# A change to a kernel

A Trainium2 kernel in raw Bass. Each change is traced through the code before it is run; then its result is given, and at the end why.

## The inputs

From the reference program:

~~~python
kernel_name = 'mk_adaln_ffn_d1_seqx_r2_c54201'
_drawn_inputs = setup_inputs
def setup_inputs(seed: int=0):
    np.random.seed(seed)
    _w = jnp.asarray
    def _rec_inputs():
        import jax
        import jax.numpy as jnp
        _rk = jax.random.key(seed)
        x = -0.000125 + 0.9999 * jax.random.normal(jax.random.fold_in(_rk, 1), (8, 512, 1024), jnp.float32)
        _lenS = 512 - jax.random.randint(jax.random.fold_in(_rk, 7), (8,), 0, max(1, 512 // 4) + 1, jnp.int32)
        _lenS2 = 512 - jax.random.randint(jax.random.fold_in(_rk, 8), (8,), 0, max(1, 512 // 4) + 1, jnp.int32)
        cond_2048 = 0.000782532 + 0.100527 * jax.random.normal(jax.random.fold_in(_rk, 11), (8, 1024), jnp.float32)
        return (x, cond_2048)
    x, cond_2048 = _rec_inputs()
    def _L0_cond_setup():
        import jax, jax.numpy as jnp
        import numpy as np
        key = jax.random.key(seed)
        k1, k2, k3 = jax.random.split(key, 3)
        B, L, D, K = (4, 2048, 1024, 4)
        x = jax.random.normal(k1, (B, L, D), dtype=jnp.float32)
        w = jax.random.normal(k2, (K, 1, D), dtype=jnp.float32) * 0.1
        b = jax.random.normal(k3, (D,), dtype=jnp.float32) * 0.1
        return {'x': x, 'w': w, 'b': b}
    _L0_cond_all = _L0_cond_setup()
    _L0_cond_in = {k: v for k, v in _L0_cond_all.items() if k in ('b',)}
    del _L0_cond_all
    def _L0_ffn_setup():
        import jax, jax.numpy as jnp
        import numpy as np
        B, S, H, E = (2, 2048, 1024, 8)
        key = jax.random.key(seed)
        k1, k2, k3 = jax.random.split(key, 3)
        x = jax.random.normal(k1, (B, S, H), dtype=jnp.float32)
        w_router = jax.random.normal(k2, (E, H), dtype=jnp.float32) * (1.0 / np.sqrt(H))
        w_experts = jax.random.normal(k3, (E, H, H), dtype=jnp.float32) * (1.0 / np.sqrt(H))
        return {'x': x, 'w_router': w_router, 'w_experts': w_experts}
    _L0_ffn_all = _L0_ffn_setup()
    _L0_ffn_in = {k: v for k, v in _L0_ffn_all.items() if k in ('w_router', 'w_experts')}
    del _L0_ffn_all
    return {'x': x, 'cond_2048': cond_2048, 'L0_cond_b': _L0_cond_in['b'], 'L0_ffn_w_router': _L0_ffn_in['w_router'], 'L0_ffn_w_experts': _L0_ffn_in['w_experts']}
def setup_inputs(seed=0):
    import zlib
    import numpy as np
    out = dict(_drawn_inputs(seed))
    spreads = {}
    factors = {}
    for name, (base, spread) in spreads.items():
        noise = np.random.default_rng([zlib.crc32(name.encode()), seed]).standard_normal(out[name].shape)
        drawn = base * np.exp(spread * noise) if base else spread * noise
        out[name] = jnp.asarray(drawn.astype(out[name].dtype))
    for name, factor in factors.items():
        out[name] = (out[name] * factor).astype(out[name].dtype)
    return out
~~~

## The kernel

This version passes the check below. Parts that the changes do not touch are left out, as marked.

~~~python
from contextlib import ExitStack
import numpy as np
import concourse.bass as bass
from concourse import mybir
ALU = mybir.AluOpType
ACT = mybir.ActivationFunctionType
AX = mybir.AxisListType
F32 = mybir.dt.float32
F32R = mybir.dt.float32r
BF16 = mybir.dt.bfloat16
I32 = mybir.dt.int32
U32 = mybir.dt.uint32
P = 128
BATCH, SEQ, H, TAPS, EXPERTS = 8, 512, 1024, 8, 8
TOKENS = BATCH * SEQ
HC = H // P
GROUP = 2
GROUPS = BATCH // GROUP
GT = GROUP * SEQ
TPG = GT // P
TILES = TOKENS // P
HALF = 512
QUARTER = H // 4
PIECE = QUARTER // HC
NO_TOKEN = 2 * TOKENS
ROW = H + 16
HI, LO = 0, 1
PHASES = TAPS
CH = 8
SETS = H // CH
STEPS = SEQ // PHASES
SIDE = PHASES * CH
USED = SIDE - CH
LOGITS = PHASES * EXPERTS
PACK = 8
PACKS = SETS // PACK
X_RING = 8
DOUBLED = PACKS
PER_BANK = HALF // SIDE - 1
BANKS = -(-SETS // PER_BANK)
CONV_BANKS = 6
MOST_BANKS = BANKS - 4
Y_BANK = BANKS - 3
def bank_sets(n):
    return range(n * PER_BANK, min((n + 1) * PER_BANK, SETS))
ENDS = sorted({(k + 1) * PACK for k in range(PACKS)} | {bank_sets(n)[-1] + 1 for n in range(BANKS)})
def on_second_queue(n):
    return n % 2 == 1 and PACKS + X_RING <= n < GROUPS * PACKS
def sets_done(g, s):
    return g * len(ENDS) + ENDS.index(s) + 1
def pack_done(n):
    return sets_done(n // PACKS, (n % PACKS + 1) * PACK)
LAST = GROUPS - 1
FIRST = 3
MOST_SLOTS = FIRST + (TOKENS - P + EXPERTS * (P - 1)) // P
RING = 2
W_AT = [30, 34, 38, 42, 46, 50, 58, 62]
Y_AT = 54
ROUNDS = -(-(MOST_SLOTS - FIRST) // RING)
SLOTS = FIRST + ROUNDS * RING + 3
C_ONES = 0
C_FIRST = C_ONES + EXPERTS
C_BASE = C_FIRST + EXPERTS
C_EXPERT = C_BASE + EXPERTS
C_NTH = C_EXPERT + EXPERTS
C_SPLIT = C_NTH + EXPERTS
C_ZERO = C_SPLIT + TILES
C_SLOT = C_ZERO + EXPERTS
C_TOKEN = C_SLOT + SLOTS
N_CONST = C_TOKEN + TILES
N_FACTORS = CH + SETS * (PHASES + EXPERTS)
FACTOR_PACKS = [(0, 1), (1, 2), (2, 4), (4, 8), (8, PACKS)]
START_SETS = PACK // 2
START_MATMULS = 24
def constants():
# ... lines 76 to 84 left out
    tile = np.arange(TILES)
    c[:, C_TOKEN:C_TOKEN + TILES] = tile // TPG * GT + tile % TPG + PHASES * p[:, None]
    before = np.concatenate([np.triu(np.ones((P, P), np.float32), 1), np.ones((P, P), np.float32)], 1)
    c[:, N_CONST:] = np.ascontiguousarray(before.view(np.uint16)[:, 1::2]).view(np.float32)
    return c
def phase_of(row):
    return (row + 1) % PHASES
def lay_out_x(x):
    v = x.reshape(GROUPS, GROUP, STEPS, PHASES, PACKS, PACK, CH)
    v = v[:, :, :, [phase_of(r) for r in range(PHASES)]]
    cur = v.transpose(0, 4, 3, 6, 5, 1, 2)
    single = np.ascontiguousarray(cur).reshape(GROUPS * PACKS, SIDE, PACK * P)
    cur = cur.reshape(GROUPS * PACKS, PHASES, CH, PACK, GROUP, STEPS)
    both = np.ones((DOUBLED, 2, PHASES, CH, PACK, GROUP, STEPS), x.dtype)
    for n in range(DOUBLED):
        both[n, 1 - n % 2] = cur[n]
        both[n, n % 2, :PHASES - 1, :, :, :, 1:] = cur[n, :PHASES - 1, :, :, :, :-1]
        both[n, n % 2, :PHASES - 1, :, :, :, 0] = 0.0
    return both.reshape(DOUBLED, P, PACK * P), single[DOUBLED:]
def lay_out_taps(w, b):
    out = np.zeros((2, PHASES, CH, PACKS, PACK, PHASES), w.dtype)
    v = w.reshape(TAPS, PACKS, PACK, CH)
    for row in range(PHASES):
        r = phase_of(row)
        for j in range(PHASES):
            if j >= r:
                out[0, row, :, :, :, j] = v[TAPS - 1 - (j - r)].transpose(2, 0, 1)
            elif row < PHASES - 1:
                out[1, row, :, :, :, j] = v[r - j - 1].transpose(2, 0, 1)
    out[1, PHASES - 1] = b.reshape(PACKS, PACK, CH).transpose(2, 0, 1)[..., None]
    sides = np.empty_like(out)
    for n in range(PACKS):
        sides[1 - n % 2, :, :, n] = out[0, :, :, n]
        sides[n % 2, :, :, n] = out[1, :, :, n]
    return sides.reshape(P, SETS, PHASES)
def lay_out_factors(w, b, router):
    v = router.reshape(EXPERTS, SETS, CH).transpose(2, 1, 0)
    v = np.broadcast_to(v, (P // CH, CH, SETS, EXPERTS)).reshape(P, SETS, EXPERTS)
    both = np.concatenate([lay_out_taps(w, b), v], 2).reshape(P, SETS * (PHASES + EXPERTS))
    delta = np.arange(P)[:, None] % CH == np.arange(CH)
    return np.concatenate([delta.astype(w.dtype), both], 1)
def build(nc, x_both, x_t, x_rows, factors_t, experts, consts, out):
    ctx = ExitStack()
    with ctx:
        def sb(name, shape, dt=F32):
            return ctx.enter_context(nc.sbuf_tensor(name, shape, dt))
        def over(name, shape, at, dt=F32):
            return nc.alloc_sbuf_tensor_at(name, shape, dt, offset=at)
        def sem(name):
            return ctx.enter_context(nc.semaphore(name))
        y_sorted = nc.dram_tensor("y_sorted", [EXPERTS * TOKENS, ROW], F32, kind="Internal").ap()
        KB = 1024
        w_at = -(-nc.sbuf_base // 32) * 32
        w_sb = sb("w_sb", [P, HC, 2, H], F32R)
        raw_at = w_at + 64 * KB
        w_first = sb("w_first", [P, HC, H])
        row_bytes = 4 * TPG * ROW
        rows_at = raw_at + 32 * KB
        rows = [sb(f"rows{k}", [P, TPG, ROW]) for k in range(2)]
        x_at = rows_at + 2 * row_bytes
        xs = sb("xs", [P, X_RING, PACK, P])
        assert nc.sbuf_base == x_at + 4 * X_RING * PACK * P
        mats = over("mats", [P, SETS, SIDE + LOGITS], w_at)
        factors = over("factors", [P, N_FACTORS], raw_at)
        delta = factors[:, 0:CH]
        factor = factors[:, CH:].rearrange("p (s n) -> p s n", n=PHASES + EXPERTS)
        w_raw = [over(f"w_raw{k}", [P, HC, H], rows_at + k * row_bytes) for k in range(2)]
        y_cols = [over(f"y_cols{k}", [P, HC, P], raw_at + (8 + 4 * k) * KB) for k in range(RING)]
        x_row = over("x_row", [P, RING, H], raw_at + 24 * KB)
        cmp = over("cmp", [P, 3, SLOTS, EXPERTS], x_at)
        assert 32 * KB <= row_bytes
        ys = [over("ys0", [P, 2, HC, P], raw_at, F32R), over("ys1", [P, 2, HC, P], x_at + 8 * KB, F32R)]
        cst = sb("cst", [P, N_CONST + P])
        before = cst[:, N_CONST:].bitcast(BF16)
        empty = sb("empty", [P, ROW - H], I32)
        warm = sb("warm", [P, 2])
        zeros = sb("zeros", [P, P], BF16)
        part = sb("part", [P, LOGITS, BANKS])
        y_blk = [sb("y_blk0", [P, 4, HC, PIECE]), over("y_blk1", [P, 4, HC, PIECE], raw_at + 16 * KB)]
        most = sb("most", [P, LOGITS])
        logits = sb("logits", [P, TPG, EXPERTS])
        top = sb("top", [P, TPG])
        pick = sb("pick", [P, TPG, EXPERTS])
        chosen = sb("chosen", [P, TPG, EXPERTS], BF16)
        place = sb("place", [P, TPG + 1, EXPERTS])
        pos = sb("pos", [P, TPG])
        pos_i = sb("pos_i", [P, GROUPS, TPG], I32)
        per = sb("per", [P, 14, EXPERTS])
        tab = sb("tab", [P, 3, SLOTS])
        one = sb("one", [P, 8])
        tab_i = sb("tab_i", [P, 3, SLOTS], I32)
        load_f = sb("load_f", [P, EXPERTS])
        load_i = sb("load_i", [P, EXPERTS + 1], I32)
        one_i = sb("one_i", [P, 8], I32)
        lead_i = sb("lead_i", [P, FIRST], I32)
        ids_all = sb("ids_all", [P, SLOTS, 2])
        idx = sb("idx", [P, RING], I32)
        def const(at, n=EXPERTS):
            return cst[:, at:at + n]
        ps = ctx.enter_context(nc.psum_tensor("ps", [P, 8, HALF], F32))
        out_banks = [4, 0]
        out_ps = [ps[:, b:b + 2, :].rearrange("p a n -> p (a n)") for b in out_banks]
        def conv_bank(n):
            return ps[:, n % CONV_BANKS, :]
        def rank_ps(g):
            return ps[:, 6 + g % 2, 0:(TPG + 1) * EXPERTS].rearrange("p (t e) -> p t e", t=TPG + 1)
        const_in = sem("const_in")
        factors_in = [sem(f"factors_in{k}") for k in range(len(FACTOR_PACKS))]
        warm_zero = sem("warm_zero")
        mats_ready = sem("mats_ready")
        empty_ready = sem("empty_ready")
        empty_out = sem("empty_out")
        ids_put = sem("ids_put")
        x_start = sem("x_start")
        x_in = [sem(f"x_in{s}") for s in range(X_RING)]
        doubled = sem("doubled")
        conv_mm = sem("conv_mm")
        conv_out = sem("conv_out")
        part_out = sem("part_out")
        most_sum = sem("most_sum")
        logit_sum = sem("logit_sum")
        chosen_ready = sem("chosen_ready")
        ranked = sem("ranked")
        pos_ready = sem("pos_ready")
        y_out = [sem(f"y_out{n}") for n in range(2)]
        route_step = sem("route_step")
        lead_known = sem("lead_known")
        rows_ready = sem("rows_ready")
        table_ready = sem("table_ready")
        first_in = [sem(f"first_in{c}") for c in range(HC)]
        raw_in = [[sem(f"raw_in{k}_{c}") for c in range(HC)] for k in range(2)]
        w_hi = sem("w_hi")
        w_split = sem("w_split")
        y_got = [sem(f"y_got{k}") for k in range(RING)]
        idx_ready = sem("idx_ready")
        dma_allowed = sem("dma_allowed")
        x_got = [sem(f"x_got{k}") for k in range(RING)]
        y_blocks = sem("y_blocks")
        ys_hi = sem("ys_hi")
        ys_lo = sem("ys_lo")
        gemm_chunk = sem("gemm_chunk")
        res_done = sem("res_done")
        row_out = [sem(f"row_out{k}") for k in range(RING)]
        Y_GOT = 5 * 16
        def load_y(queue, row, k, column):
            src = y_sorted[bass.ds(row, P), :]
            pieces = src[:, 0:H].rearrange("(t i) (q f) -> i q t f", t=4, q=4)
            for q in range(4):
                queue.dma_start(y_blk[k][32 * q:32 * q + 32, :, :, :].rearrange("p t m f -> p t (m f)"),
                                pieces[:, q]).then_inc(y_got[k], 16)
            queue.dma_start(column.rearrange("p s n -> p (s n)"), src[:, H:H + 2]).then_inc(y_got[k], 16)
        block = ctx.enter_context(nc.Block(no_gpsimd_drain=True))
        def load_x(queue, n):
            s = n % X_RING
            if n >= X_RING:
                queue.wait_ge(conv_mm, pack_done(n - X_RING))
            if n < DOUBLED:
                queue.dma_start(xs[:, s, :, :].rearrange("p c t -> p (c t)"), x_both[n]).then_inc(x_in[s], 16)
            else:
                side = (1 - n % 2) * SIDE
                queue.dma_start(xs[side:side + SIDE, s, :, :].rearrange("p c t -> p (c t)"), x_t[n - DOUBLED]).then_inc(x_in[s], 16)
        def load_factors(queue, k):
            a, b = FACTOR_PACKS[k]
            cols = slice(0 if k == 0 else CH + a * PACK * (PHASES + EXPERTS), CH + b * PACK * (PHASES + EXPERTS))
            queue.dma_start(factors[:, cols], factors_t[:, cols]).then_inc(factors_in[k], 16)
        @block.sync
        def _(sp):
            def lead_row(n):
                return sp.value_load(lead_i[0:1, n:n + 1], min_val=0, max_val=EXPERTS * TOKENS - P)
            def chunk(e, c):
                return experts[bass.ds(e, 1), :, c, :].rearrange("e p f -> (e p) f")
            def load_lead_slot(t):
                sp.wait_ge(lead_known, t + 1)
                row = lead_row(t)
                sp.wait_ge(y_out[t % 2], (t // 2 + 1) * TPG * 16)
                load_y(sp, row, t % RING, ids_all[:, t:t + 1, :])
            def load_slot(t, k):
                row = sp.value_load(tab_i[0:1, 0, bass.ds(t, 1)], min_val=0, max_val=EXPERTS * TOKENS - P)
                load_y(sp, row, k, ids_all[:, bass.ds(t, 1), :])
            def replace_raw(t, loads):
                new = sp.value_load(tab_i[0:1, 2, bass.ds(t, 1)], min_val=0, max_val=2)
                for k in range(2):
                    with sp.If(new == k + 1):
                        nth = sp.value_load(tab_i[0:1, 1, bass.ds(t, 1)], min_val=1, max_val=EXPERTS - 1)
                        with sp.If(nth < loads - 1):
                            e = sp.value_load(load_i[0:1, bass.ds(nth + 1, 1)], min_val=0, max_val=EXPERTS - 1)
                            for c in range(HC):
                                sp.wait_ge(w_split, nth * HC + (c + 1))
                                sp.dma_start(w_raw[k][:, c, :], chunk(e, c)).then_inc(raw_in[k][c], 16)
            load_factors(sp, 0)
# ... lines 275 to 283 left out
            load_factors(sp, 4)
            for n in range(6, GROUPS * PACKS):
                if n == W_AT[0]:
                    sp.wait_ge(lead_known, 1)
# ... lines 288 to 300 left out
            sp.wait_ge(rows_ready, 1)
            sp.wait_ge(y_out[1], 2 * TPG * 16)
            for t in range(FIRST, FIRST + RING):
                sp.wait_ge(y_blocks, t - 1)
# ... lines 305 to 307 left out
            def load_raw(k):
                with sp.If(k < loads):
                    e = sp.value_load(load_i[0:1, k:k + 1], min_val=0, max_val=EXPERTS - 1)
                    for c in range(HC):
                        sp.dma_start(w_raw[k][:, c, :], chunk(e, c)).then_inc(raw_in[k][c], 16)
            def load_behind(t, k):
                sp.wait_ge(y_blocks, t + 2)
                load_slot(t + 3, (FIRST + k + 1) % RING)
# ... lines 316 to 331 left out
        def _(act):
# ... lines 333 to 341 left out
            def evict(g, b):
                n = g * BANKS + b
                if b == 0 and g >= 2:
                    act.wait_ge(y_out[g % 2], TPG * 16)
                if b == 0 and g >= 1:
                    act.wait_ge(most_sum, g)
                    act.wait_ge(logit_sum, g)
                sets = bank_sets(b)
                act.wait_ge(conv_mm, sets_done(g, sets[-1] + 1))
                m = len(sets)
                to = rows[g % 2][:, :, sets[0] * CH:(sets[0] + m) * CH].rearrange("p j (c i) -> p j c i", i=CH)
                nc.scalar.copy(part[:, :, b], conv_bank(n)[:, PER_BANK * SIDE:]).then_inc(part_out, 1)
                nc.scalar.copy(to, conv_bank(n)[:, 0:m * SIDE].rearrange("p (c j i) -> p j c i", j=PHASES, i=CH)).then_inc(conv_out, 1)
                for passed in range(g * PACKS, (g + 1) * PACKS):
                    if sets[0] < (passed % PACKS + 1) * PACK <= sets[-1] + 1 and on_second_queue(passed + X_RING):
                        load_x(act, passed + X_RING)
            def high(c, raw, arrived, count):
                act.wait_ge(arrived, count)
                nc.scalar.copy(w_sb[:, c, HI, :], raw[:, c, :]).then_inc(w_hi, 1)
            def high_y(t, k):
                act.wait_ge(y_blocks, t + 1)
                nc.scalar.copy(ys[k][:, HI, :, :].rearrange("p c s -> p (c s)"),
                               y_cols[k][:, :, :].rearrange("p c s -> p (c s)")).then_inc(ys_hi, 1)
            def high_w(t):
                new = act.value_load(tab_i[0:1, 2, bass.ds(t, 1)], min_val=0, max_val=2)
                for k in range(2):
                    with act.If(new == k + 1):
                        nth = act.value_load(tab_i[0:1, 1, bass.ds(t, 1)], min_val=1, max_val=EXPERTS - 1)
                        for c in range(HC):
                            act.wait_ge(gemm_chunk, (t - 1) * HC + (c + 1))
                            high(c, w_raw[k], raw_in[k][c], nth * 8 + 8 * (1 - k))
            for g in range(LAST):
                for b in range(BANKS):
                    evict(g, b)
            ready = [c for c in range(HC)]
            for b in range(BANKS):
                if b == Y_BANK:
                    act.wait_ge(w_split, 2)
                    high_y(0, 0)
                evict(LAST, b)
                while ready and 2 * PACK * (ready[0] + 1) <= bank_sets(b)[-1] + 1:
                    act.wait_ge(conv_mm, sets_done(LAST, 2 * PACK * (ready[0] + 1)))
                    c = ready.pop(0)
                    high(c, w_first, first_in[c], 16)
            high_y(1, 1)
            act.wait_ge(gemm_chunk, HC)
            high_y(2, 0)
            high_y(FIRST, FIRST % RING)
# ... lines 390 to 399 left out
        def _(dve):
            V = nc.vector
            V.memset(zeros[:, :], 0.0).then_inc(warm_zero, 1)
            V.memset(warm[:, :], 0.0).then_inc(warm_zero, 1)
            def build_mats(first, n):
                sets = slice(first, first + n)
                shape = [P, n, PHASES, CH]
                spread = factor[:, sets, 0:PHASES].unsqueeze(3).to_broadcast(shape)
                V.tensor_tensor(mats[:, sets, 0:SIDE].rearrange("p c (j i) -> p c j i", i=CH), spread,
                                delta.unsqueeze(1).unsqueeze(1).to_broadcast(shape), ALU.mult)
                V.tensor_tensor(mats[:, sets, SIDE:].rearrange("p c (j e) -> p c j e", e=EXPERTS), spread,
                                factor[:, sets, PHASES:].unsqueeze(2).to_broadcast(shape), ALU.mult).then_inc(mats_ready, 1)
            def double(n):
                s = n % X_RING
                dve.wait_ge(x_in[s], (n // X_RING + 1) * 16)
                new, old = (1 - n % 2) * SIDE, n % 2 * SIDE
                V.tensor_copy(xs[old:old + USED, s, :, :].rearrange("p c (b t) -> p (c b) t", b=GROUP)[:, :, 1:],
                              xs[new:new + USED, s, :, :].rearrange("p c (b t) -> p (c b) t", b=GROUP)[:, :, :STEPS - 1]
                              ).then_inc(doubled, 1)
            steps = [0]
            def step(ins):
                steps[0] += 1
                ins.then_inc(route_step, 1)
                dve.wait_ge(route_step, steps[0])
            def sum_most(g):
                dve.wait_ge(part_out, g * BANKS + MOST_BANKS)
                V.tensor_reduce(most[:, :], part[:, :, 0:MOST_BANKS], AX.X, ALU.add).then_inc(most_sum, 1)
            def choose(g):
                def per_token(a):
                    return a.unsqueeze(2).to_broadcast([P, TPG, EXPERTS])
                def per_tile(a):
                    return a.unsqueeze(1).to_broadcast([P, TPG, EXPERTS])
                dve.wait_ge(part_out, (g + 1) * BANKS)
                flat = logits[:, :, :].rearrange("p t e -> p (t e)")
                V.tensor_reduce(flat, part[:, :, MOST_BANKS:], AX.X, ALU.add).then_inc(logit_sum, 1)
                dve.wait_ge(logit_sum, g + 1)
                dve.wait_ge(most_sum, g + 1)
                step(V.tensor_tensor(flat, flat, most[:, :], ALU.add))
                step(V.tensor_reduce(top[:, :], logits[:, :, :], AX.X, ALU.max))
# ... lines 439 to 445 left out
            def place_rows(g):
                dve.wait_ge(ranked, g + 1)
                dve.wait_ge(chosen_ready, g + 1)
                start = const(C_BASE) if g == 0 else base
                step(V.tensor_tensor(place[:, :, :], rank_ps(g), start.unsqueeze(1).to_broadcast([P, TPG + 1, EXPERTS]), ALU.add))
                step(V.tensor_tensor(pick[:, :, :], place[:, 0:TPG, :], chosen[:, :, :], ALU.mult))
                step(V.tensor_reduce(pos[:, :], pick[:, :, :], AX.X, ALU.add))
                V.tensor_copy(pos_i[:, g, :], pos[:, :]).then_inc(pos_ready, 1)
                step(V.tensor_copy(base, place[:, TPG, :]))
            count, lead, others, rest, start, n_of, flag, more, nth, tmp, tail, done, sign = (per[:, i, :] for i in range(1, 14))
            full_row = one[:, 5:6]
            def find_lead():
                step(V.tensor_tensor(count, base, const(C_BASE), ALU.subtract))
                step(V.tensor_reduce(one[:, 0:1], count, AX.X, ALU.max))
                step(V.scalar_tensor_tensor(out=tmp, in0=count, scalar=one[:, 0:1], in1=const(C_FIRST), op0=ALU.is_equal,
                                            op1=ALU.mult))
                step(V.tensor_reduce(one[:, 0:1], tmp, AX.X, ALU.max))
                step(V.tensor_scalar(lead, const(C_FIRST), one[:, 0:1], None, ALU.is_equal))
                step(V.tensor_scalar(one[:, 0:1], one[:, 0:1], -1.0, float(EXPERTS), ALU.mult, ALU.add))
                step(V.tensor_copy(one_i[:, 0:1], one[:, 0:1]))
                step(V.tensor_tensor(tmp, lead, const(C_BASE), ALU.mult))
                step(V.tensor_reduce(full_row, tmp, AX.X, ALU.add))
                V.tensor_copy(lead_i[:, 0:1], full_row).then_inc(lead_known, 1)
            limit = one[:, 6:7]
            def next_slot(most):
                step(V.tensor_tensor(count, base, const(C_BASE), ALU.subtract))
                step(V.scalar_tensor_tensor(out=done, in0=count, scalar=most, in1=lead, op0=ALU.min, op1=ALU.mult))
                step(V.tensor_reduce(limit, done, AX.X, ALU.add))
                step(V.tensor_scalar(one[:, 7:8], limit, full_row, -float(P), ALU.add, ALU.add))
                return one[:, 7:8]
            def second_slot():
                row = next_slot(float(2 * P))
                step(V.tensor_scalar(limit, limit, float(P), None, ALU.add))
                V.tensor_copy(lead_i[:, 1:2], row).then_inc(lead_known, 1)
            def third_slot():
                V.tensor_copy(lead_i[:, 2:3], next_slot(limit)).then_inc(lead_known, 1)
            def count_slots():
                many = cmp[:, :, :, :].rearrange("p a s e -> p (a s e)")[:, 0:EXPERTS * TILES].rearrange("p (e t) -> p e t", e=EXPERTS)
                step(V.tensor_tensor(count, base, const(C_BASE), ALU.subtract))
                step(V.tensor_tensor(tmp, count, done, ALU.subtract))
                step(V.tensor_tensor(many, tmp.unsqueeze(2).to_broadcast([P, EXPERTS, TILES]),
                                     const(C_SPLIT, TILES).unsqueeze(1).to_broadcast([P, EXPERTS, TILES]), ALU.is_gt))
                step(V.tensor_reduce(n_of, many, AX.X, ALU.add))
# ... lines 489 to 510 left out
            def slot_table():
                def per_slot(a):
                    return a.unsqueeze(1).to_broadcast([P, SLOTS, EXPERTS])
                nths = const(C_SLOT, SLOTS).unsqueeze(2).to_broadcast([P, SLOTS, EXPERTS])
                late, inside, val = (cmp[:, i, :, :] for i in range(3))
# ... lines 516 to 519 left out
                step(V.tensor_tensor(val, val, per_slot(tmp), ALU.add))
                step(V.tensor_tensor(val, val, inside, ALU.mult))
                step(V.tensor_reduce(tab[:, 0, :], val, AX.X, ALU.add))
                step(V.tensor_scalar(tab[:, 0, :], tab[:, 0, :], full_row, None, ALU.add))
                V.tensor_copy(tab_i[:, 0, :], tab[:, 0, :]).then_inc(rows_ready, 1)
                step(V.tensor_tensor(val, inside, per_slot(nth), ALU.mult))
                step(V.tensor_reduce(tab[:, 1, :], val, AX.X, ALU.add))
                step(V.scalar_tensor_tensor(out=val, in0=late, scalar=0.0, in1=per_slot(sign), op0=ALU.is_equal, op1=ALU.mult))
                step(V.tensor_reduce(tab[:, 2, :], val, AX.X, ALU.add))
                step(V.tensor_copy(tab_i[:, 1:3, :], tab[:, 1:3, :]))
                into = cmp[:, 0, 0:EXPERTS, :]
                step(V.tensor_tensor(tmp, flag, const(C_EXPERT), ALU.mult))
                step(V.tensor_tensor(into, const(C_NTH).unsqueeze(2).to_broadcast([P, EXPERTS, EXPERTS]),
                                     more.unsqueeze(1).to_broadcast([P, EXPERTS, EXPERTS]), ALU.is_equal))
                step(V.tensor_tensor(into, into, tmp.unsqueeze(1).to_broadcast([P, EXPERTS, EXPERTS]), ALU.mult))
                step(V.tensor_reduce(load_f[:, :], into, AX.X, ALU.add))
                step(V.tensor_copy(load_i[:, 0:EXPERTS], load_f[:, :]))
                step(V.tensor_scalar(one[:, 3:4], one[:, 2:3], -float(FIRST), None, ALU.add))
                step(V.tensor_scalar(one[:, 4:5], one[:, 3:4], -1.0, None, ALU.add))
                step(V.tensor_copy(one_i[:, 6:8], one[:, 3:5]))
                step(V.tensor_scalar(one_i[:, 5:6], one_i[:, 6:7], RING.bit_length() - 1, None, ALU.logical_shift_right))
                step(V.tensor_scalar(one_i[:, 3:4], one_i[:, 7:8], RING.bit_length() - 1, None, ALU.logical_shift_right))
                V.tensor_copy(one_i[:, 1:2], more[:, EXPERTS - 1:EXPERTS]).then_inc(table_ready, 1)
            def low(n, c, raw):
                dve.wait_ge(w_hi, n * HC + (c + 1))
                V.tensor_tensor(w_sb[:, c, LO, :], raw[:, c, :], w_sb[:, c, HI, :].bitcast(F32), ALU.subtract
                                ).then_inc(w_split, 1)
            def turn_blocks(t, k, nth_of_ring):
                dve.wait_ge(y_got[k], nth_of_ring * Y_GOT)
                if not (isinstance(t, int) and t < FIRST):
                    dve.wait_ge(gemm_chunk, (t - 1) * HC)
                V.transpose(y_cols[k][:, :, :].rearrange("p m (t i) -> p t m i", t=4), y_blk[k][:, :, :, :]).then_inc(y_blocks, 1)
            def low_y(t, k):
                dve.wait_ge(ys_hi, t + 1)
                V.tensor_tensor(ys[k][:, LO, :, :].rearrange("p c s -> p (c s)"),
                                y_cols[k][:, :, :].rearrange("p c s -> p (c s)"),
                                ys[k][:, HI, :, :].rearrange("p c s -> p (c s)").bitcast(F32), ALU.subtract).then_inc(ys_lo, 1)
            def residual(t, k, nth_of_ring):
                dve.wait_ge(gemm_chunk, (t + 1) * HC)
                dve.wait_ge(x_got[k], nth_of_ring * 16)
                V.tensor_tensor(x_row[:, k, :], out_ps[k], x_row[:, k, :], ALU.add).then_inc(res_done, 1)
            def low_w(t):
                new = dve.value_load(tab_i[0:1, 2, bass.ds(t, 1)], min_val=0, max_val=2)
                for k in range(2):
                    with dve.If(new == k + 1):
                        nth_load = dve.value_load(tab_i[0:1, 1, bass.ds(t, 1)], min_val=1, max_val=EXPERTS - 1)
                        for c in range(HC):
                            low(nth_load, c, w_raw[k])
            for n in range(PACKS):
                for k, (first, _) in enumerate(FACTOR_PACKS):
                    if n == first:
                        dve.wait_ge(factors_in[k], 16)
                if n == 0:
                    build_mats(0, START_SETS)
                    build_mats(START_SETS, PACK - START_SETS)
                else:
                    build_mats(n * PACK, PACK)
            dve.wait_ge(const_in, 16)
            sum_most(0)
            for g in range(1, GROUPS):
                n = g * PACKS
                for k in range(3):
                    double(n + k)
                choose(g - 1)
                for k in range(3, 6):
                    double(n + k)
                place_rows(g - 1)
                double(n + 6)
                if g == 1:
                    find_lead()
                elif g == 2:
                    second_slot()
                else:
                    third_slot()
                double(n + 7)
                for k in range(8, PACKS, 2):
                    if g == LAST:
                        low(0, k // 2 - 4, w_first)
                    if g == LAST and k == PACKS - 2:
                        dve.wait_ge(w_split, 3)
                        turn_blocks(0, 0, 1)
                    double(n + k)
                    double(n + k + 1)
                if g < LAST:
                    sum_most(g)
            low(0, 4, w_first)
            low(0, 5, w_first)
            low_y(0, 0)
            sum_most(LAST)
            low(0, 6, w_first)
            dve.wait_ge(w_split, 4)
            turn_blocks(1, 1, 1)
            choose(LAST)
            low(0, 7, w_first)
            low_y(1, 1)
            place_rows(LAST)
            turn_blocks(2, 0, 2)
            count_slots()
# ... lines 618 to 624 left out
            low_w(FIRST)
            last = dve.value_load(one_i[0:1, 3:4], min_val=0, max_val=ROUNDS - 1)
            full = dve.value_load(one_i[0:1, 5:6], min_val=0, max_val=ROUNDS)
            with dve.Fori(0, ROUNDS) as i:
                with dve.If(i < last + 1):
                    for k in range(RING):
                        t = i * RING + (FIRST + k)
                        r = (FIRST + k) % RING
                        turn_blocks(t + 1, (r + 1) % RING, i + ((FIRST + k + 1) // RING + 1))
                        residual(t - 1, (r + 1) % RING, i + ((FIRST + k - 1) // RING + 1))
                        low_y(t + 1, (r + 1) % RING)
                        low_w(t + 1)
            with dve.If(last < full):
                residual(last * RING + (FIRST + 1), (FIRST + 1) % RING, last + ((FIRST + 1) // RING + 1))
        @block.tensor
        def _(pe):
            def conv(g, s):
                n, b = g * PACKS + s // PACK, s // PER_BANK
                if s % PACK == 0:
                    if n == 0:
                        pe.wait_ge(mats_ready, 1)
                        pe.wait_ge(x_start, 16)
                    elif g == 0:
                        pe.wait_ge(mats_ready, n + 2)
                        pe.wait_ge(x_in[n % X_RING], (n // X_RING + 1) * 16)
                    else:
                        pe.wait_ge(doubled, n - PACKS + 1)
                if g == 0 and s == START_SETS:
                    pe.wait_ge(mats_ready, 2)
                    pe.wait_ge(x_in[0], 16)
                sets = bank_sets(b)
                bank = g * BANKS + b
                if s == sets[0] and bank >= CONV_BANKS:
                    pe.wait_ge(conv_out, bank - CONV_BANKS + 1)
                k = s - sets[0]
                to = conv_bank(bank).rearrange("p (u n) -> p u n", n=SIDE)[:, k:PER_BANK + 1:PER_BANK - k, :]
                mm = nc.tensor.matmul(to, xs[:, n % X_RING, s % PACK, :], mats[:, s, :].rearrange("p (u n) -> p u n", n=SIDE),
                                      start=(s == sets[0]), stop=(s == sets[-1]), skip_group_check=True)
                if s + 1 in ENDS:
                    mm.then_inc(conv_mm, 1)
            def rank(g):
                pe.wait_ge(chosen_ready, g + 1)
                pe.wait_ge(const_in, 16)
                if g >= 2:
                    pe.wait_ge(pos_ready, g - 1)
                nc.tensor.matmul(rank_ps(g)[:, 0:TPG, :], before[:, 0:P], chosen[:, :, :], start=True, stop=False,
                                 skip_group_check=True)
                for t in range(TPG):
                    mm = nc.tensor.matmul(rank_ps(g)[:, t + 1:, :], before[:, P:],
                                          chosen[:, t, :].unsqueeze(1).to_broadcast([P, TPG - t, EXPERTS]),
                                          start=False, stop=(t == TPG - 1), skip_group_check=True)
                mm.then_inc(ranked, 1)
            pe.wait_ge(warm_zero, 1)
            for n in range(START_MATMULS):
                nc.tensor.matmul(ps[:, 7, 0:P], zeros[:, :], zeros[:, :], start=True, stop=True, skip_group_check=True)
            for g in range(GROUPS):
                for s in range(SETS):
                    if g and s == 3 * PACK:
                        rank(g - 1)
                    conv(g, s)
            def gemm(t, k, nth):
                pe.wait_ge(ys_lo, t + 1)
                if not (isinstance(t, int) and t < RING):
                    pe.wait_ge(res_done, t - 1)
                for c in range(HC):
                    if nth is None:
                        pe.wait_ge(w_split, c + 1)
                    elif c % 2 == 0 and nth is not True:
                        pe.wait_ge(w_split, nth * HC + (c + 2))
                    for a, b in ((HI, HI), (HI, LO), (LO, HI)):
                        for f in range(2):
                            mm = nc.tensor.matmul(out_ps[k][:, f * HALF:(f + 1) * HALF], ys[k][:, a, c, :],
                                                  w_sb[:, c, b, f * HALF:(f + 1) * HALF],
                                                  start=(c == 0 and (a, b) == (HI, HI)),
                                                  stop=(c == HC - 1 and (a, b) == (LO, HI)))
                    mm.then_inc(gemm_chunk, 1)
                    if nth is None and c == 2:
                        rank(LAST)
            def load_of(t):
                return pe.value_load(tab_i[0:1, 1, bass.ds(t, 1)], min_val=0, max_val=EXPERTS - 1)
            pe.wait_ge(conv_out, GROUPS * BANKS - 4)
            gemm(0, 0, None)
            pe.wait_ge(conv_out, GROUPS * BANKS)
            gemm(1, 1, True)
            gemm(2, 0, True)
            pe.wait_ge(table_ready, 1)
            last = pe.value_load(one_i[0:1, 3:4], min_val=0, max_val=ROUNDS - 1)
            full = pe.value_load(one_i[0:1, 5:6], min_val=0, max_val=ROUNDS)
            with pe.Fori(0, ROUNDS) as i:
                with pe.If(i < last + 1):
                    gemm(i * RING + FIRST, FIRST % RING, load_of(i * RING + FIRST))
                    with pe.If(i < full):
                        gemm(i * RING + (FIRST + 1), (FIRST + 1) % RING, load_of(i * RING + (FIRST + 1)))
        @block.gpsimd
        def _(pool):
            G = nc.gpsimd
            last_row = pool.alloc_register("last_row")
            last_token = pool.alloc_register("last_token")
            pool.reg_mov(last_row, EXPERTS * TOKENS - 1)
            pool.reg_mov(last_token, TOKENS - 1)
            def put_ids(g):
                G.tensor_copy(rows[g % 2][:, :, H:].bitcast(I32),
                              const(C_TOKEN + g * TPG, TPG).unsqueeze(2).to_broadcast([P, TPG, ROW - H])).then_inc(ids_put, 1)
            G.memset(empty[:, :], NO_TOKEN).then_inc(empty_ready, 1)
            pool.wait_ge(const_in, 16)
            put_ids(0)
            put_ids(1)
            def at(ap):
                return bass.IndirectOffsetOnAxis(ap=ap.bitcast(U32), axis=0)
            def scatter_y(g):
                pool.wait_ge(ids_put, g + 1)
                pool.wait_ge(conv_out, (g + 1) * BANKS)
                pool.wait_ge(pos_ready, g + 1)
                pool.sem_inc(dma_allowed, 1)
                for j in range(TPG):
                    if g < LAST - 1:
                        pool.wait_ge(conv_mm, pack_done((g + 1) * PACKS + 3 + j))
                    G.indirect_dma_start(y_sorted, at(pos_i[:, g, j:j + 1]), rows[g % 2][:, j, :], None, bounds_check=last_row,
                                         oob_is_err=False).then_inc(y_out[g % 2], 16)
            def gather_x(k, index):
                pool.sem_inc(dma_allowed, 1)
                G.indirect_dma_start(x_row[:, k, :], None, x_rows, at(index), bounds_check=last_token,
                                     oob_is_err=False).then_inc(x_got[k], 16)
            def scatter(t, k, index):
                pool.wait_ge(res_done, t + 1)
                pool.sem_inc(dma_allowed, 1)
                G.indirect_dma_start(out, at(index), x_row[:, k, :], None, bounds_check=last_token,
                                     oob_is_err=False).then_inc(row_out[k], 16)
            def look_up(t, k, nth_of_ring, looked):
                pool.wait_ge(y_got[k], nth_of_ring * Y_GOT)
                column = ids_all[:, t:t + 1, 0] if isinstance(t, int) else ids_all[:, bass.ds(t, 1), 0]
                G.tensor_copy(idx[:, k:k + 1], column.bitcast(I32)).then_inc(idx_ready, 1)
                pool.wait_ge(idx_ready, looked)
            pool.wait_ge(empty_out, 16)
            scatter_y(0)
            scatter_y(1)
            pool.wait_ge(y_out[0], TPG * 16)
            put_ids(2)
            scatter_y(2)
            pool.wait_ge(y_out[1], TPG * 16)
            put_ids(LAST)
            pool.wait_ge(w_split, HC)
            for t in range(RING):
                look_up(t, t, 1, t + 1)
                gather_x(t, idx[:, t:t + 1])
            scatter_y(LAST)
            scatter(0, 0, idx[:, 0:1])
            pool.wait_ge(row_out[0], 16)
# ... lines 773 to 796 left out
            pool.wait_ge(y_got[(FIRST + 4) % RING], (last + ((FIRST + 4) // RING + 1)) * Y_GOT)
            pool.wait_ge(x_got[FIRST % RING], (last + (FIRST // RING + 2)) * 16)
            pool.wait_ge(row_out[FIRST % RING], (last + (FIRST // RING + 1)) * 16)
            pool.wait_ge(row_out[(FIRST + 1) % RING], (full + (FIRST + 1) // RING) * 16)
def kernel(x, cond_2048, L0_cond_b, L0_ffn_w_router, L0_ffn_w_experts):
# ... lines 802 to 809 left out
    arrays = {
# ... lines 811 to 813 left out
        "factors_t": lay_out_factors(conv_w, conv_b, router),
        "experts": _np.asarray(L0_ffn_w_experts).reshape(EXPERTS, H, 4, HC, PIECE).transpose(0, 2, 4, 3, 1).reshape(EXPERTS, P, HC, H),
        "consts": constants(),
    }
    arrays = {k: _np.ascontiguousarray(v) for k, v in arrays.items()}
    nc = _bacc.Bacc("TRN2", target_bir_lowering=False, num_devices=1)
    args = [nc.dram_tensor(k, v.shape, _mybir.dt.from_np(v.dtype), kind="ExternalInput").ap() for k, v in arrays.items()]
    out = nc.dram_tensor("out", (TOKENS, H), _mybir.dt.float32, kind="ExternalOutput").ap()
    build(nc, *args, out)
    r = _run(nc, [arrays], core_ids=[0])
    return r.results[0]["out"].reshape(BATCH, SEQ, H)
~~~

## The check

Each version is built for the chip and then run in the instruction-level simulator with its race detector on. The run must end, and the outputs must be finite and agree with the reference within bounds. A version can fail by a data race, a semaphore race, a deadlock, NaN or inf, wrong values, a read of memory that it has not written, or a refusal by the build. The simulator fills memory that was never written with NaN and refuses most reads of bytes that still belong to an earlier tile.

## Change 1, to the kernel above

~~~diff
--- before.py
+++ after.py
@@ -25,6 +25,7 @@
 NO_TOKEN = 2 * TOKENS
 ROW = H + 16
 HI, LO = 0, 1
+PRODUCTS = ((HI, HI), (HI, LO), (LO, HI))
 PHASES = TAPS
 CH = 8
 SETS = H // CH
@@ -691,12 +692,17 @@
                         pe.wait_ge(w_split, c + 1)
                     elif c % 2 == 0 and nth is not True:
                         pe.wait_ge(w_split, nth * HC + (c + 2))
-                    for a, b in ((HI, HI), (HI, LO), (LO, HI)):
-                        for f in range(2):
-                            mm = nc.tensor.matmul(out_ps[k][:, f * HALF:(f + 1) * HALF], ys[k][:, a, c, :],
-                                                  w_sb[:, c, b, f * HALF:(f + 1) * HALF],
-                                                  start=(c == 0 and (a, b) == (HI, HI)),
-                                                  stop=(c == HC - 1 and (a, b) == (LO, HI)))
+                    def product(a, b, f, upper):
+                        rows = slice(upper * P // 2, (upper + 1) * P // 2)
+                        return nc.tensor.matmul(out_ps[k][:, f * HALF:(f + 1) * HALF], ys[k][rows, a, c, :],
+                                                w_sb[rows, c, b, f * HALF:(f + 1) * HALF],
+                                                start=(c == 0 and (a, b) == (HI, HI) and upper == f),
+                                                stop=(c == HC - 1 and (a, b) == (LO, HI) and upper != f),
+                                                tile_position=(upper * P // 2, 0))
+                    for a, b in PRODUCTS:
+                        for cross in range(2):
+                            for upper in range(2):
+                                mm = product(a, b, upper ^ cross, upper)
                     mm.then_inc(gemm_chunk, 1)
                     if nth is None and c == 2:
                         rank(LAST)
~~~

### Trace

1. The diff, hunk by hunk.
- Hunk 1 adds the constant `PRODUCTS = ((HI, HI), (HI, LO), (LO, HI))`. It touches no buffer.
- Hunk 2, in `gemm`, replaces each 128-row matmul by two 64-row matmuls with `tile_position=(0, 0)` and `(64, 0)`. It touches `ys[k]`, `w_sb`, `out_ps[k]` (banks 4,5 for k=0 and 0,1 for k=1), the `start`/`stop` flags, a local name `rows`, and the instruction that carries `gemm_chunk`.

2. The name `rows`. The assignment `rows = slice(...)` sits inside `product`, so it is local there. The list `rows` used by `evict`, `put_ids` and `scatter_y` keeps its binding. `P // 2` parses as `(upper * P) // 2`, giving 0:64 and 64:128.

3. Operand legality. `ys[k][rows, a, c, :]` is [64, 128] and `w_sb[rows, c, b, f*512:(f+1)*512]` is [64, 512]. Both are F32R in SBUF and both start at partition `upper*64`. The output is [128, 512] fp32, one full bank, starting at partition 0. The Trainium skill, "TensorE: Matmul & The Clock Gate", states that the tile's row must match the start partition of both inputs and its column the start partition of the output. Here (0,0) and (64,0) match. Whether float32r may be row tiled, the Trainium skill does not say, so a refusal on that ground stays open. The bytes read are the same ones that `high_y`, `low_y`, `high` and `low` write over all 128 partitions, so no new unwritten read arises.

4. The loop by hand, for t=0, k=0, c=0, with f = upper ^ cross and bank = 4 + f.
- m1: (HI,HI), cross 0, upper 0, f 0, bank 4, row tile 0, start true.
- m2: (HI,HI), cross 0, upper 1, f 1, bank 5, row tile 64, start true.
- m3: (HI,HI), cross 1, upper 0, f 1, bank 5, row tile 0, start false.
- m4: (HI,HI), cross 1, upper 1, f 0, bank 4, row tile 64, start false.
- m5: (HI,LO), cross 0, upper 0, bank 4, tile 0. m6: bank 5, tile 64. m7: bank 5, tile 0. m8: bank 4, tile 64.
- m9 to m12 repeat the pattern for (LO,HI). m12 carries `then_inc(gemm_chunk, 1)`.
For a middle chunk, c=4, all twelve have start and stop false. For c=7, m11 (bank 5, upper 0) and m12 (bank 4, upper 1) have `upper != f` and carry stop.

5. Are the accumulation flags right? Bank 4 is first written by m1 and bank 5 by m2, each with start. No later start falls in either bank during the slot. The last writer of bank 5 is m11 and of bank 4 is m12 at c=7, and both carry stop. Each bank receives 8 chunks × 3 products × 2 halves = 48 matmuls. Each (product, f, upper) triple appears once per chunk, since `upper ^ cross` covers both values of f for each upper. In exact program-order arithmetic the sum equals the old one, apart from fp32 summation order.

6. Do the semaphore counts hold? `gemm_chunk` still rises once per chunk: 8 after t=0, 16 after t=1, 24 after t=2. `residual` waits `(t + 1) * HC`, `turn_blocks` waits `(t - 1) * HC` and `high_w` waits `(t - 1) * HC + (c + 1)`, all unchanged. The increment now sits on a tile-64 matmul while m11 on tile 0 is issued just before it. The same skill page states that matmuls start and end in program order, so an increment on the last one covers the earlier ones. No wait is removed: `pe.wait_ge(ys_lo, t + 1)`, `pe.wait_ge(res_done, t - 1)` and the `w_split` waits stand above the changed lines. No new cycle of waits is formed.

7. Can two different row tiles write one bank at the same time? The Trainium skill, "PSUM — Partial Sum Buffer", states that different row tiles cannot access the same bank at once and that software must synchronise them. It reports a collision error when two such writes meet in one bank × quadrant. Every output here covers partitions 0 to 127, so any two writes to one bank share all four quadrants.
- m1 and m2: different tiles, banks 4 and 5. This pair is clean.
- m2 and m3: m2 is tile 64 into bank 5, and m3, the very next instruction, is tile 0 into bank 5. Different row tiles, same bank, same 512 columns.
- m3 and m4: banks 5 and 4, clean as a pair.
- m4 and m5: tile 64 into bank 4, then tile 0 into bank 4. The same conflict again.
- m1 and m4 also share bank 4 on different tiles. m3 lies between them on m1's tile, which may separate them in practice, but no semaphore does.
Is there a line between m2 and m3 that holds m3 back? `product` issues only the matmul. The inner loops `for cross` and `for upper` contain no `wait_ge`, no `then_inc` and no drain. The PE never waits on `gemm_chunk`. Program order of completion, used in step 6, does not give exclusion: matmuls on different row groups start a few nanoseconds apart and run overlapped. m3 needs only tile 0, which m1 frees at about the time m2 is finishing. m1 and m2 are of equal length and m2 started later, so m3 can begin while m2 is still writing bank 5. Nothing orders the pair.

8. The chunk and slot boundaries. m12 of chunk c (bank 4, tile 64) is followed by m1 of chunk c+1 (bank 4, tile 0). The only line between them is a `w_split` wait, which is signalled by the DVE and says nothing about m12. For `nth is True` there is no wait at all. For k=1 the same pattern lands on banks 0 and 1.

9. The neighbours of the new matmuls. At t=0, c=2, `rank(LAST)` writes `rank_ps(3)` in bank 7 with the full array, a bank distinct from 4 and 5. Before `gemm(0, 0, None)`, `pe.wait_ge(conv_out, GROUPS * BANKS - 4)` waits for 72, with BANKS = 19. The last four conv banks are 72 to 75, which map to physical banks 0 to 3. Banks 4 and 5 (numbers 70 and 71) are evicted by then. `gemm(1, 1, True)` waits for 76 before banks 0 and 1 are used. These orderings hold. The left-out parts of `slot_table` and `choose` feed only the values of `nth` and do not decide step 7.

10. Weighing. Flags, sums, counts and waits are sound. The fault that is present on every schedule is the unsynchronised write of two row tiles into one bank, first met at m2/m3 in bank 5 during `gemm(0, 0, None)`, c=0. A build refusal of tiled float32r operands, or of a group that mixes tile positions, would come earlier but has no support in the printed lines. A pass would need the adjacent cross-tile pair to be treated as ordered by the queue. The forecast is a PSUM bank conflict reported as a data race.

Verdict before the run: it fails with a data race (chance of passing: 27 in 100).

### Result

The version failed with a data race.

~~~text
PsumBankConflict: PSUM bank conflict (core 0): PE WRITE(ps) and the earlier PE WRITE(ps) both use PSUM bank 5, partitions 0-31, and nothing orders them: the earlier instruction is PE instruction #565 and engine PE is only synchronized with PE instructions through #547. PSUM collision: two Tensor Engine matmuls from different row tiles (stationary operands at SBUF partitions 64 and 0, tiling mode 64x128) write the same PSUM bank quadrant (partitions 0-127 and 0-127) without ordering. The PE array runs different row tiles of one tiling mode concurrently; on trn2 this is NRT error 1004 (PSUM_COLLISION) at 4 or more fp32 columns per matmul and silently wrong sums at 1-2 columns.
Prior Instruction I-4135 :  PE Matmult out=[dt.float32@ps_set+2560:[[4096, 128], [1, 512]]] in=[dt.float32r@w_sb_set+1049088:[[16384, 64], [1, 512]], dt.float32r@ys0_57_set+131072:[[2048, 64], [1, 128]]] start_tensor_calc=True stop_tensor_calc=False tile_size=(64, 128) tile_position=(64, 0) 
Current Instruction I-4136 :  PE Matmult out=[dt.float32@ps_set+2560:[[4096, 128], [1, 512]]] in=[dt.float32r@w_sb_set+512:[[16384, 64], [1, 512]], dt.float32r@ys0_57_set:[[2048, 64], [1, 128]]] start_tensor_calc=False stop_tensor_calc=False tile_size=(64, 128) tile_position=(0, 0) 
~~~

## Trying a fix

Step 7 found it: I-4135 is m2 (row tile 64, bank 5) and I-4136 is m3 (row tile 0, bank 5); PE is synchronized only through #547, before #565. Every change of `cross`, step 8's chunk boundaries included, needs a completion wait or no change of tile.

~~~diff
--- before.py
+++ after.py
@@ -225,4 +225,5 @@
         ys_lo = sem("ys_lo")
         gemm_chunk = sem("gemm_chunk")
+        tiles_done = sem("tiles_done")
         res_done = sem("res_done")
         row_out = [sem(f"row_out{k}") for k in range(RING)]
@@ -698,10 +699,14 @@
                                                 w_sb[rows, c, b, f * HALF:(f + 1) * HALF],
                                                 start=(c == 0 and (a, b) == (HI, HI) and upper == f),
-                                                stop=(c == HC - 1 and (a, b) == (LO, HI) and upper != f),
+                                                stop=(c == HC - 1 and (a, b) == (LO, HI) and upper == f),
                                                 tile_position=(upper * P // 2, 0))
-                    for a, b in PRODUCTS:
-                        for cross in range(2):
+                    for turn in range(2):
+                        cross = turn ^ (c % 2)
+                        for a, b in PRODUCTS:
                             for upper in range(2):
                                 mm = product(a, b, upper ^ cross, upper)
+                        if turn == 0:
+                            mm.then_inc(tiles_done, 1)
+                            pe.wait_ge(tiles_done, t * HC + (c + 1))
                     mm.then_inc(gemm_chunk, 1)
                     if nth is None and c == 2:
~~~

Each chunk changes tiles once, behind a wait for the sixth matmul; in-order completion covers the five before it. Alternating `cross` keeps chunk boundaries on the same tile and bank, and `res_done` orders reuse of a slot's banks. Chunk 7 ends with `upper == f`, so the stops fit. The count is one per chunk. New risks are registers for the dynamic waits and checks of groups that mix tiles. Chance of passing: 85 in 100.

The patched version passed the check.

The run confirms the wait on `tiles_done` and the alternating `cross`; float32r tiling and mixed groups pass the check, though the patched version was not run on a chip. The patch cures the fault and gives up the overlap of the two row tiles at the middle of each chunk. "Each chunk changes tiles once" is false: the tile alternates at every matmul; the pairing of tile and bank changes once. "Alternating `cross` keeps chunk boundaries on the same tile and bank" is false in the same way: the last matmul of a chunk is on tile 64 and the first of the next is on tile 0 in the other bank, and only the pairing stays. A change of `cross` always gives each bank the other tile, so "or no change of tile" is no alternative to the wait; the chunk boundaries need none because `cross` does not change there.

## Why change 1 failed

The deciding rule comes from the Trainium skill, "PSUM — Partial Sum Buffer": different row tiles may not use one bank at once, and software must keep them apart. The kernel before the change issued only full 128-row matmuls, so no second row tile existed.

A run on a chip would also end in an error: at 512 columns that page and the message both give error 1004 (not run).

The trace in hindsight. Two side sentences do not hold in full, and neither bears on the verdict. Step 8's "The only line between them is a `w_split` wait" misses that at t=0, c=2 `rank(LAST)` and its waits stand between m12 and the next m1, and that with `nth` from `load_of` the step from an even c to an odd one has no wait at all. Step 9's claim that the left-out parts "feed only the values of `nth`" is wrong, since `val` also gives the slot rows in `tab[:, 0, :]` and `chosen` feeds `rank` and `place_rows`. Step 7 decided the case. The counts hold: 48 matmuls per bank, BANKS = 19, waits of 72 and 76. The results settle the doubts of steps 3 and 10: the build accepted row-tiled float32r operands and a group mixing tile positions, and queue order did not count as ordering. The failing run stopped before the m4/m5 pair and step 8's boundary pair; the patched version has neither. Step 7's timing of when m3 can begin was an estimate; the absent wait carried the finding. The verdict rested on no left-out lines.

To carry over. When a 128-row matmul is split with `tile_position` into row tiles, list bank and tile for each matmul in issue order, across loop boundaries too. Two row tiles of one tiling mode writing one bank quadrant need separate banks or quadrants, or a wait for the earlier write to complete, such as a semaphore wait, since in-order completion on the PE does not keep them apart.
